# A change to a kernel

A Trainium2 kernel in raw Bass. Each change is traced through the code before it is run; then its result is given, and at the end why.

## The inputs

From the reference program:

~~~python
kernel_name = 'mk_adaln_d2_jaxref_r8_4f40ed'
~~~

The reference program's inputs, by name, type and shape:

~~~text
L0_attn_x: float32 [16, 512, 128]
L0_attn_w_attn: float32 [128, 384]
L0_attn_w_proj: float32 [128, 128]
L0_ffn_W_r: float32 [128, 128]
L0_ffn_W_k: float32 [128, 128]
L0_ffn_W_v: float32 [128, 128]
L0_ffn_mu_r: float32 [128]
L0_ffn_mu_k: float32 [128]
L0_c: float32 [16, 128]
L0_wmod: float32 [128, 768]
L1_attn_Wq: float32 [128, 128]
L1_attn_Wk: float32 [128, 128]
L1_attn_Wv: float32 [128, 128]
L1_attn_Wg: float32 [128, 128]
L1_attn_Wo: float32 [128, 128]
L1_attn_gn_w: float32 [128]
L1_attn_gn_b: float32 [128]
L1_ffn_Wqkv: float32 [384, 128]
L1_ffn_bqkv: float32 [384]
L1_ffn_Wo: float32 [128, 128]
L1_ffn_bo: float32 [128]
L1_ffn_g1: float32 [128]
L1_ffn_be1: float32 [128]
L1_ffn_g2: float32 [128]
L1_ffn_be2: float32 [128]
L1_ffn_Wg: float32 [8, 128]
L1_ffn_W1: float32 [8, 128, 512]
L1_ffn_b1: float32 [8, 512]
L1_ffn_W2: float32 [8, 512, 128]
L1_ffn_b2: float32 [8, 128]
L1_c: float32 [16, 128]
L1_wmod: float32 [128, 768]
~~~

## The kernel

This version passes the check below. Parts that the changes do not touch are left out, as marked.

~~~python
from contextlib import ExitStack
import concourse.bass as bass
from concourse import mybir
F32 = mybir.dt.float32
I32 = mybir.dt.int32
U32 = mybir.dt.uint32
ALU = mybir.AluOpType
ACT = mybir.ActivationFunctionType
AX = mybir.AxisListType
B, T, C = 16, 512, 128
P = 128
TPB = T // P
NT = B * TPB
H, D = 16, 8
EPS = 1e-5
EPS_DEN = 1e-6
GATE_MIN = 0.25
FH, FD = 4, 32
E, DF = 8, 512
FC = DF // P
SLOTS = 71
CAP = B * T + P
TO, RS, MR, XO, GO = P, P + 1, P + 2, P + 3, 2 * P + 3
ROW = 3 * P + 3
# ... lines 25 to 73 stand in the diff
                sp.dma_start(craw[0:16, :], A["L0_c"]).then_inc(s_c, 16)
                sp.dma_start(craw[16:32, :], A["L1_c"]).then_inc(s_c, 16)
                sp.dma_start(K.ident[:, :], A["k_ident"]).then_inc(ident_in, 16)
                for l in range(2):
                    sp.dma_start(wmod[l][:, :], A[f"L{l}_wmod"]).then_inc(s_mod, 16)
                for g in range(4):
# ... lines 80 to 116 stand in the diff
                pe.wait_ge(ident_in, 16)
                pe.transpose(ps[0][:, 0:32], craw[:, :], K.ident[0:32, 0:32]).then_inc(csT, 1)
                pe.wait_ge(silu_done, 1)
                pe.wait_ge(s_mod, 32)
                kinds = [(0, 0), (0, 1), (0, 3), (0, 4), (1, 0), (1, 1), (0, 2), (0, 5), (1, 2)]
                for i, (l, k) in enumerate(kinds):
                    mm = pe.matmul(ps[1][:, 16 * i:16 * i + 16], wmod[l][:, k * P:(k + 1) * P],
                                   sc[:, 16 * l:16 * l + 16], start=True, stop=True)
                mm.then_inc(mod_ps, 1)
# ... lines 126 to 206 stand in the diff
    v.tensor_tensor(K.var[:, n], m20, m21, ALU.add).then_inc(var_ready, 1)
    v.wait_ge(var_ready, 5 * part + 2)
    v.scalar_tensor_tensor(out=K.std[:, n], in0=K.diff[:, n], scalar=P / 4.0, in1=K.diff[:, n],
                           op0=ALU.mult, op1=ALU.mult).then_inc(var_ready, 1)
    v.wait_ge(var_ready, 5 * part + 3)
    v.tensor_tensor(K.var[:, n], K.var[:, n], K.std[:, n], ALU.add).then_inc(var_ready, 1)
    v.tensor_tensor(K.diff[:, n], mean0, mean1, ALU.add).then_inc(var_ready, 1)
    v.wait_ge(std_ready, part + 1)
    v.reciprocal(K.rstd[:, n], K.std[:, n]).then_inc(rstd_ready, 1)
    v.wait_ge(rstd_ready, 2 * part + 1)
    v.wait_ge(var_ready, 5 * part + 5)
    v.scalar_tensor_tensor(out=K.nmr[:, n], in0=K.diff[:, n], scalar=-0.5, in1=K.rstd[:, n],
                           op0=ALU.mult, op1=ALU.mult).then_inc(rstd_ready, 1)
def finish_stats_scalar(act, K, var_ready, std_ready, rstd_ready, part=0, n=slice(0, NT)):
    act.wait_ge(var_ready, 5 * part + 4)
    act.activation(K.std[:, n], K.var[:, n], ACT.Sqrt, bias=K.eps[:, 0:1], scale=1.0 / P).then_inc(std_ready, 1)
    act.wait_ge(rstd_ready, 2 * part + 2)
def tile_stats(v, K, x, n, done):
    v.bn_stats(K.bn[:, ds(n, 1), :].rearrange("p a f -> p (a f)"), x[:, ds(n, 1), :].rearrange("p a f -> p (a f)"))\
     .then_inc(done, 1)
def attention(nc, A, K, layer):
    J = 9 if layer == 0 else 8
# ... lines 229 to 232 left out
    K.cleared = sorted(nc.released_uncleared_semaphores)
    with ExitStack() as ctx:
        sb = lambda n, s, d=F32: ctx.enter_context(nc.sbuf_tensor(f"a{layer}_{n}", s, d))
        sem = lambda n: ctx.enter_context(nc.semaphore(f"a{layer}_{n}"))
        pb = lambda n: ctx.enter_context(nc.psum_tensor(f"a{layer}_{n}", [P, 512], F32))
        pS = [pb(f"pS{c}") for c in range(3)]
        pR, pT, pQ, pI, pO = pb("pR"), pb("pT"), pb("pQ"), pb("pI"), pb("pO")
# ... lines 240 to 242 left out
        vv = sb("vv", [P, TPB, H, J])
# ... lines 244 to 265 left out
        var_ready, std_ready, rstd_ready = sem("var"), sem("std"), sem("rstd")
        half_done, tab_in = sem("half_done"), sem("tab_in")
        xn_ready, xn_T, hT_ready = sem("xn_ready"), sem("xn_T"), sem("hT_ready")
        qkv_ps, v_ready, e_ready, qk_ready = sem("qkv_ps"), sem("v_ready"), sem("e_ready"), sem("qk_ready")
        ones_set, relu_done = sem("ones_set"), sem("relu_done")
# ... lines 271 to 274 left out
        den_done, rec_done, y_ready, y_T, yT_ready = (sem("den_done"), sem("rec_done"), sem("y_ready"),
                                                      sem("y_T"), sem("yT_ready"))
# ... lines 277 to 282 stand in the diff
        qk_free = qk_ready if layer == 0 else rope_read
        def tile(t, n):
# ... lines 285 to 342 left out
        def vec_qk(v, b, t, start=False):
            m = 4 * b + t
            pQ = bank_of(b, t, start)
            if layer == 0:
                v.wait_ge(e_ready, m + 1)
                v.wait_ge(v_ready, m + 1)
                slot_free(v, b, t)
                two = lambda a: a.rearrange("p (a f) -> p a f", a=2)
                v.scalar_tensor_tensor(out=qk[:, :, t, :], in0=two(pQ[:, 0:2 * P]), scalar=1.0,
                                       in1=two(eb[:, t % 2, :]), op0=ALU.add, op1=ALU.max).then_inc(qk_ready, 1)
            else:
                v.wait_ge(v_ready, m + 1)
                wait(v, qk_ready, 2 * b + t // 2)
                v.tensor_tensor(ra[:, t % 2, :], pQ[:, 0:2 * P], K.rope_c[:, t, :], ALU.mult).then_inc(rope_b, 1)
                pv = pQ[:, 0:2 * P].rearrange("p (g u i) -> p g u i", u=2, i=D // 2)
                rv = rb[:, t % 2, :].rearrange("p (g u i) -> p g u i", u=2, i=D // 2)
                sv = K.rope_s[:, t, :].rearrange("p (g u i) -> p g u i", u=2, i=D // 2)
                v.tensor_tensor(rv[:, :, 0, :], pv[:, :, 1, :], sv[:, :, 0, :], ALU.mult).then_inc(rope_b, 1)
                v.tensor_tensor(rv[:, :, 1, :], pv[:, :, 0, :], sv[:, :, 1, :], ALU.mult).then_inc(rope_read, 1)
# ... lines 362 to 368 left out
        def pool_kv(pool, b, u):
# ... lines 370 to 374 left out
            rows = vv[:, t:t + 2, :, :].rearrange("p t h j -> p (t h) j")
# ... lines 376 to 378 left out
        def pe_states(pe, b, t):
            n = 4 * b + t
            pe.wait_ge(kv_ready, 2 * b + t // 2 + 1)
            flat = kv[:, t, :, :, :].rearrange("p h j i -> p (h j i)")
# ... lines 383 to 409 left out
        def pe_transpose_y(pe, at, b, t):
            pe.wait_ge(y_ready, 2 * at[0] + at[1] + 1)
            evacuated(pe, b, t)
            if layer == 0:
                pe.transpose(pI[:, YT:YT + P], y[:, t % 2, :], K.ident[:, :]).then_inc(y_T, 1)
            else:
                pe.transpose(pI[:, YT:YT + P], y[:, 0, :], K.ident[:, :])
                pe.transpose(pI[:, YT + P:YT + 2 * P], y[:, 1, :], K.ident[:, :]).then_inc(y_T, 1)
# ... lines 418 to 423 stand in the diff
                mm = pe.matmul(pO[:, k * P:(k + 1) * P], yT[:, k, :], tile(K.wgate[:, 0 if layer == 0 else 2, :, :], b),
                               start=True, stop=True)
            mm.then_inc(proj_ps, 1)
# ... lines 427 to 474 left out
        def vec_sum(v, b, t):
# ... lines 476 to 478 left out
            rows = D
            if t > 0:
                v.wait_ge(inter_ready, 3 * b + t)
                rows = D + 1
# ... lines 483 to 515 left out
        def vec_y(v, b, u):
            n = 2 * b + u
            v.wait_ge(rec_done, n + 1)
            wait(v, y_T, 2 * n if layer == 0 else n)
            v.tensor_tensor(y[:, :, :].rearrange("p t (h j) -> p (t h) j", h=H),
                            nd[:, :, :, 0:D].rearrange("p t h j -> p (t h) j"),
                            rec.unsqueeze(2).to_broadcast([P, 2 * H, D]), ALU.mult).then_inc(y_ready, 1)
        def vec_residual(v, b, u):
            n = 2 * b + u
            v.wait_ge(proj_ps, n + 1)
# ... lines 526 to 531 stand in the diff
        def act_gate(act, b, slot):
            act.wait_ge(gate_ps, b + 1)
            wait(act, yT_ready, 2 * b - 4)
            act.activation(gate[slot], pT[:, :], ACT.Silu).then_inc(gate_ready, 1)
            act.preload_act_table_set("sqrt_and_others")
        def pe_gate(pe, b):
            pe.wait_ge(hT_ready, b + 1)
# ... lines 539 to 655 left out
        def vec_step(v, b, u):
            ta, tb, more = 2 * u, 2 * u + 1, known(b, 1)
            cur, last, ready = pair(b, u, 0), pair(b, u, -1), pair(b, u, -2)
            out, done = pair(b, u, -3), pair(b, u, -4)
# ... lines 660 to 737 left out
                    pool_kv(pool, *ahead)
        with nc.Block() as block:
# ... lines 740 to 747 stand in the diff
                pe_transpose_x(pe, 1)
                pe.wait_ge(v_ready, 4)
# ... lines 750 to 753 left out
                for b in range(2, B - 2):
                    pe_step(pe, b, 0)
                    pe_step(pe, b, 1)
                for b in range(B - 2, B + 2):
                    for u in range(2):
# ... lines 759 to 771 stand in the diff
                    act_gate(act, 0, 0)
# ... lines 773 to 778 stand in the diff
                        act_step(act, b, 1, 0)
                else:
                    for i in range(0, (B - 4) // 3):
# ... lines 782 to 784 left out
                for b in range(B - 2, B + 1):
                    for u in range(2):
                        act_step(act, b, u, b, ahead=False)
                if layer == 1:
# ... lines 789 to 801 stand in the diff
                for b in range(B - 1, B + 2):
                    for u in range(2):
                        vec_step(v, b, u)
                v.wait_ge(x_done, NP)
                if layer == 1:
                    v.wait_ge(x_back, 4 * 16)
                    for n in range(8):
                        tile_stats(v, K, K.X, n, bn_done)
                    v.wait_ge(bn_done, 8)
                    finish_stats_vector(v, K, var_ready, std_ready, rstd_ready, 1, slice(0, 8))
            @block.gpsimd
            def _(pool):
# ... lines 814 to 824 stand in the diff
                        pool_step(pool, b, 1, 0)
                else:
                    for i in range(0, (B - 4) // 3):
                        for k in range(3):
                            pool_step(pool, 3 * i + 2 + k, 0, 2 + k)
                            pool_step(pool, 3 * i + 2 + k, 1, 2 + k)
# ... lines 831 to 840 stand in the diff
                    for i, v in enumerate(("g1", "be1", "g2", "be2")):
                        sp.dma_start(K.rows[:, i, :], row(A["L1_ffn_" + v]).to_broadcast([P, P])).then_inc(tab_in, 16)
                    sp.dma_start(K.w1[:, :, 0:DF], A["L1_ffn_W1"].rearrange("e d f -> d e f")).then_inc(tab_in, 16)
                    sp.dma_start(K.w2[:, :, :, :], A["L1_ffn_W2"].rearrange("e (c p) f -> p e c f", p=P)).then_inc(tab_in, 16)
# ... lines 845 to 850 stand in the diff
                    for b in range(0, B - 1):
                        sp.wait_ge(x_done, 2 * b + 2)
                        sp.dma_start(by_batch[ds(b, 1), :, :, :].rearrange("o p t f -> (o p) t f"),
                                     K.X[:, ds(4 * b, 4), :]).then_inc(x_out, 16)
                    for t in range(TPB):
                        sp.wait_ge(x_done, 2 * (B - 1) + t // 2 + 1)
                        sp.dma_start(by_batch[B - 1, :, t, :], K.X[:, 4 * (B - 1) + t, :]).then_inc(x_out, 16)
# ... lines 858 to 864 left out
def token_shift_ffn(nc, A, K):
    with ExitStack() as ctx:
        sb = lambda n, s, d=F32: ctx.enter_context(nc.sbuf_tensor(f"f_{n}", s, d))
        sem = lambda n: ctx.enter_context(nc.semaphore(f"f_{n}"))
        pb = lambda n: [ctx.enter_context(nc.psum_tensor(f"f_{n}{i}", [P, 512], F32)) for i in range(2)]
        pT, pK, pR, pV = pb("pT"), pb("pK"), pb("pR"), pb("pV")
# ... lines 871 to 873 left out
        var_ready, std_ready, rstd_ready = sem("var"), sem("std"), sem("rstd")
# ... lines 875 to 882 left out
        prep_in, prep_set, rows_ps, rows_ready, prep_ps, prep_done = (
            sem("prep_in"), sem("prep_set"), sem("rows_ps"), sem("rows_ready"), sem("prep_ps"), sem("prep_done"))
        cols_ps = (pK[1], pR[1])
# ... lines 886 to 891 stand in the diff
                act.activation(xn[:, t, :], K.X[:, ds(4 * b + t, 1), :].rearrange("p a f -> p (a f)"), ACT.Identity,
                               bias=K.nmr[:, ds(4 * b + t, 1)], scale=K.rstd[:, ds(4 * b + t, 1)]).then_inc(xn_ready, 1)
        def act_h(act, b, p):
            act.wait_ge(xn_T, 4 * b + 4)
            wait(act, xr_ready, b - 1)
            act.activation(h[:, p, 1:T + 1], pT[p][:, :], ACT.Identity, bias=K.mod[:, SB0, ds(b, 1)],
                           scale=K.mod[:, CB0, ds(b, 1)]).then_inc(h_ready, 1)
# ... lines 899 to 916 left out
        def pe_kr(pe, b, p):
# ... lines 918 to 922 left out
            for t in range(TPB):
                mm = pe.matmul(pR[p][:, t * P:(t + 1) * P], xr[:, p, t * P:(t + 1) * P], K.W[:, W_RT, :],
# ... lines 925 to 944 left out
        def pe_v(pe, b, p):
            pe.wait_ge(ka_ready, b + 1)
            wait(pe, x_done, b - 1)
            for t in range(TPB):
                if t == TPB // 2:
                    pe.wait_ge(ka_half, b + 1)
                mm = pe.matmul(pV[p][:, t * P:(t + 1) * P], ka[:, p, t * P:(t + 1) * P],
                               K.wgate[:, 1, ds(b, 1), :].rearrange("p a f -> p (a f)"), start=True, stop=True)
            mm.then_inc(v_ps, 1)
        def vec_gate(v, b, p):
# ... lines 955 to 957 left out
            v.tensor_tensor(pV[p][:, :], pV[p][:, :], sg[:, p, :], ALU.mult).then_inc(vm_ready, 1)
        def vec_stats(v, b):
            for t in range(TPB):
                tile_stats(v, K, K.X, 4 * b + t, bn_done)
        def vec_residual(v, b, p):
            v.wait_ge(vm_ready, b + 1)
# ... lines 964 to 975 stand in the diff
                v.tensor_copy(b1_rows[:, k, :], pV[k][:, :]).then_inc(rows_ready, 1)
            v.tensor_copy(bo_col[:, :], cols_ps[0][:, 0:E]).then_inc(rows_ready, 1)
        def pe_columns(pe):
            pe.wait_ge(rows_ready, 3)
            for k in range(2):
                for c in range(FC):
                    pe.transpose(cols_ps[k][:, c * P:(c + 1) * P], b1_rows[:, k, c * P:(c + 1) * P], K.ident[:, :])
# ... lines 983 to 987 left out
            for i, w in enumerate((W_FQ, W_FK, W_FV)):
                mm = pe.matmul(bias_ps[i], K.W[:, w, :], bo_col[:, :], start=True, stop=True)
# ... lines 990 to 1033 left out
        def vec_step(v, s, p):
            if there(s + 1):
                vec_mix(v, s + 1, 1 - p)
            if there(s - 1):
                vec_gate(v, s - 1, 1 - p)
            if there(s - 2):
                vec_stats(v, s - 2)
            if there(s - 1):
                vec_residual(v, s - 1, 1 - p)
# ... lines 1043 to 1057 left out
        with nc.Block() as block:
# ... lines 1059 to 1073 left out
                run(act, act_step)
            @block.vector
# ... lines 1076 to 1081 stand in the diff
                run(v, vec_step, between=vec_router)
                v.wait_ge(x_done, B)
# ... lines 1084 to 1100 stand in the diff
def attend_and_route(nc, A, K, slot_row, expert):
    G = NT // 4
    left = sorted(set(nc.released_uncleared_semaphores) - set(K.cleared))
    UG, RG, VG = 7, 6, 5
    with ExitStack() as ctx:
        sb = lambda n, s, d=F32: ctx.enter_context(nc.sbuf_tensor(f"m_{n}", s, d))
        sem = lambda n: ctx.enter_context(nc.semaphore(f"m_{n}"))
        pb = lambda n: ctx.enter_context(nc.psum_tensor(f"m_{n}", [P, 512], F32))
        pT, pq, pk, pS, pO = (pb(n) for n in ("pT", "pq", "pk", "pS", "pO"))
        rows_ps = ctx.enter_context(nc.psum_tensor("m_rows_ps", [P, 3 * 512], F32))
# ... lines 1111 to 1119 left out
        U, S = sb("U", [P, 4 * UG, P]), sb("S", [P, 4 * RG, ROW])
        hT, qT = sb("hT", [P, 4 * P]), sb("qT", [P, 2, 4 * P])
        kc, kx = sb("kc", [P, 2, 4 * P]), K.kx
# ... lines 1123 to 1128 left out
        x_in = [sem(f"x_in{g}") for g in range(G)]
        stats, var_ready, std_ready, rstd_ready = sem("stats"), sem("var"), sem("std"), sem("rstd")
        xn_ready, h1_ready, h_ready = sem("xn_ready"), sem("h1_ready"), sem("h_ready")
        h_T, hT_ready, q_ps, k_ps, v_ps = sem("h_T"), sem("hT_ready"), sem("q_ps"), sem("k_ps"), sem("v_ps")
# ... lines 1133 to 1137 left out
        gate_done, xb_ready, mask_ready, lg_ready = sem("gate_done"), sem("xb_ready"), sem("mask_ready"), sem("lg_ready")
        before, ones, steps = (sb(n, [P, P]) for n in ("before", "ones", "steps"))
        tie, caps, ids = sb("tie", [P, E]), sb("caps", [P, E]), sb("ids", [P, NT])
        c8, ubn = K.c8, sb("ubn", [P, 4, 6])
        uln, umv, pick, raw = sb("uln", [P, 8]), sb("umv", [P, 16, 2]), sb("pick", [P, 8, E]), sb("raw", [P, 16, E])
# ... lines 1143 to 1154 left out
        chain, hot_ready, pos_ps, pos_read, dest_ready = (sem("chain"), sem("hot_ready"), sem("pos_ps"), sem("pos_read"),
# ... lines 1156 to 1158 left out
        ones_set, pads_out, pads_ready = sem("ones_set"), sem("pads_out"), sem("pads_ready")
        gate_in = [sem(f"gate_in{i}") for i in range(RG)]
        xb_in, rows_out = [sem(f"xb_in{i}") for i in range(RG)], [sem(f"rows_out{i}") for i in range(RG)]
        flat = lambda t: t[:, :, :].rearrange("p a b -> p (a b)")
# ... lines 1163 to 1210 left out
        def pe_T(pe, g):
            pe.wait_ge(h_ready, g + 1)
            wait(pe, hT_ready, g)
            for t in range(4):
                mm = pe.transpose(pT[:, t * P:(t + 1) * P], U[:, 4 * (g % UG) + t, :], K.ident[:, :])
# ... lines 1216 to 1226 left out
        def pe_v(pe, g):
# ... lines 1228 to 1231 left out
            for t in range(4):
                mm = pe.matmul(pv[:, t, :], hT[:, t * P:(t + 1) * P], K.wv[:, :], start=True, stop=True)
# ... lines 1234 to 1478 left out
        def x_stats(v, s):
            for g in x_groups.get(s, []):
                if g >= 4:
                    v.wait_ge(x_in[g], 16)
                for n in range(4 * g, 4 * g + 4):
                    tile_stats(v, K, K.X, n, stats)
        def vec_step(v, s, link):
            if there(s - 2):
                vec_u(v, s - 2)
                vec_logits(v, s - 2)
                vec_stats(v, s - 2)
            if even(s - 5) and s < G:
                vec_dest(v, link, (s - 5) // 2)
            if there(s):
                vec_max(v, s)
                vec_shift(v, s)
            if there(s - 2):
                vec_var(v, s - 2)
            x_stats(v, s)
            if s in PARTS:
                v.wait_ge(stats, 4 * (PARTS[s][2] - 2))
                vec_x_var(v, *part_of(s))
            if even(s - 4) and s < G:
                vec_choose(v, link, (s - 4) // 2)
            if there(s):
                vec_total(v, s)
                vec_reciprocal(v, s)
                vec_probs(v, s)
                vec_transpose(v, s)
            if s in PARTS:
                vec_x_offset(v, *part_of(s))
            if s == G or s == G + 1:
                vec_dest(v, link, s - 10)
            if G - 1 <= s <= G + 1:
                vec_choose(v, link, s - 9)
            if s == G + 1:
                vec_dest(v, link, s - 9)
# ... lines 1516 to 1545 left out
        def run(e, step, before={}):
# ... lines 1547 to 1594 left out
                def link(ins):
                    count[0] += 1
                    ins.then_inc(chain, 1)
                    v.wait_ge(chain, count[0])
# ... lines 1599 to 1639 left out
def run_experts(nc, A, K, slot_row, expert, out):
    ROWS = 20
    with ExitStack() as ctx:
        sb = lambda n, s, d=F32: ctx.enter_context(nc.sbuf_tensor(f"x_{n}", s, d))
        sem = lambda n: ctx.enter_context(nc.semaphore(f"x_{n}"))
        pb = lambda n: ctx.enter_context(nc.psum_tensor(f"x_{n}", [P, 512], F32))
        pT, pA, pB, pZ = ([pb(f"{n}{i}") for i in range(2)] for n in ("pT", "pA", "pB", "pZ"))
# ... lines 1647 to 1770 left out
        def pool_places(pool, r):
            n, at = min(4, SLOTS - 4 * r), 4 * r % ROWS
# ... lines 1773 to 1892 left out
def build(nc, A, out):
    K = Kept()
    with ExitStack() as ctx:
        sb = lambda n, s, d=F32: ctx.enter_context(nc.sbuf_tensor(n, s, d))
        sem = lambda n: ctx.enter_context(nc.semaphore(n))
        K.X = sb("X", [P, NT, P])
        K.bn, K.diff, K.var, K.std = sb("bn", [P, NT, 6]), sb("diff", [P, NT]), sb("var", [P, NT]), sb("std", [P, NT])
        K.rstd, K.nmr, K.eps = sb("rstd", [P, NT]), sb("nmr", [P, NT]), sb("eps", [P, 1])
        K.ident, K.utri = sb("ident", [P, P]), sb("utri", [P, P])
        K.W = sb("W", [P, 11, P])
        K.wg8, K.cols, K.mod, K.tab = sb("wg8", [P, E]), sb("cols", [P, 10]), sb("mod", [P, 6, B]), sb("tab", [P, 3, P])
        K.gw = sb("gw", [P, P])
        K.bo, K.rows, K.mask = sb("bo", [P, P]), sb("rows", [P, 4, P]), sb("mask", [2, P + 32])
        K.kx, K.ax = sb("kx", [P, 2, FH, 4 * P]), sb("ax", [P, 2, 4, 4 * P])
# ... lines 1907 to 1912 stand in the diff
            K.wqkv0, K.wo1, K.cmat = sb2("wqkv0", [P, 3 * P]), sb2("wo1", [P, P]), sb2("cmat", [P, P])
            K.blk = sb2("blk", [P, H, 9])
            K.rope_c, K.rope_s = sb2("rope_c", [P, TPB, 2 * P]), sb2("rope_s", [P, TPB, 2 * P])
# ... lines 1916 to 1928 left out
def kernel(**inputs):
# ... lines 1930 to 1933 left out
    arrays, A = {}, {}
    for name in _INS:
        a = np.ascontiguousarray(inputs[name])
        arrays[f"in_{name}_dram"] = a
        A[name] = nc.dram_tensor(f"in_{name}_dram", a.shape, mybir.dt.from_np(a.dtype), kind="ExternalInput").ap()
    for name, a in constants().items():
        arrays[f"in_{name}_dram"] = a
        A[name] = nc.dram_tensor(f"in_{name}_dram", a.shape, mybir.dt.from_np(a.dtype), kind="ExternalInput").ap()
    A["xs"] = nc.dram_tensor("xs", (B * T, C), F32, kind="Internal").ap()
    A["ys"] = nc.dram_tensor("ys", (E * CAP + (SLOTS - NT) * P, ROW), F32, kind="Internal").ap()
# ... lines 1944 to 1947 left out
~~~

## The check

Each version is built for the chip and then run in the instruction-level simulator with its race detector on. The run must end, and the outputs must be finite and agree with the reference within bounds. A version can fail by a data race, a semaphore race, a deadlock, NaN or inf, wrong values, a read of memory that it has not written, or a refusal by the build. The simulator fills memory that was never written with NaN and refuses most reads of bytes that still belong to an earlier tile.

## Change 1, to the kernel above

~~~diff
--- before.py
+++ after.py
@@ -25,49 +25,41 @@
 NEG = -2.0 ** 100
 PE_ = P + E
 ds = bass.ds
-W_PROJT, W_RT, W_KT, W_Q1, W_K1, W_V1, W_G1, W_FQ, W_FK, W_FV, W_FO = range(11)
+W_VT, W_RT, W_KT, W_Q1, W_K1, W_V1, W_G1, W_FQ, W_FK, W_FV, W_FO = range(11)
 SA0, CA0, SB0, CB0, SA1, CA1 = range(6)
 MU_R, MU_K, GN_W, GN_B, BQ, BK, BV, G1, BE1, BVO = range(10)
 def wait(e, sem, value):
     if isinstance(value, int) and value <= 0:
         return
     e.wait_ge(sem, value)
+def clamp(v, link, out, x, tmp):
+    link(v.scalar_tensor_tensor(out=tmp[0], in0=x, scalar=-1.0, in1=x, op0=ALU.mult, op1=ALU.max))
+    link(v.tensor_scalar(tmp[1], x, 0.0, 2.0, ALU.is_ge, ALU.mult))
+    link(v.tensor_scalar(tmp[0], tmp[0], GATE_MIN, None, ALU.max))
+    link(v.scalar_tensor_tensor(out=out, in0=tmp[1], scalar=-1.0, in1=tmp[0], op0=ALU.add, op1=ALU.mult))
+def linked(v, chain):
+    count = [0]
+    def link(ins):
+        count[0] += 1
+        ins.then_inc(chain, 1)
+        v.wait_ge(chain, count[0])
+    return link
 def prologue(nc, A, K):
     with ExitStack() as ctx:
         sb = lambda n, s, d=F32: ctx.enter_context(nc.sbuf_tensor(n, s, d))
         sem = lambda n: ctx.enter_context(nc.semaphore(n))
-        ps = [ctx.enter_context(nc.psum_tensor(f"p0_{i}", [P, 512], F32)) for i in range(8)]
+        ps = [ctx.enter_context(nc.psum_tensor(f"p0_{i}", [P, 512], F32)) for i in range(3)]
         craw = sb("craw", [32, P])
         wmod = [sb(f"wmod{l}", [P, 6 * P]) for l in range(2)]
-        raw = sb("raw", [P, 12, P])
-        raw8 = sb("raw8", [E, P])
         sc = sb("sc", [P, 32])
         sc_rep = sb("sc_rep", [P, 8, 16])
-        gates = sb("gates", [P, 3, 16])
-        bv_rep = sb("bv_rep", [P, P])
-        bo_row = sb("bo_row", [P, P])
-        diag = sb("diag", [P, 2, 4, P])
-        ct = [sb(f"ct{i}", [P, P]) for i in range(3)]
+        gates = sb("gates", [P, 48])
         cg = [sb(f"cg{i}", [P, 48]) for i in range(3)]
-        s_c, s_w, s_v, s_tab, s_mod = sem("s_c"), sem("s_w"), sem("s_v"), sem("s_tab"), sem("s_mod")
+        s_c, s_mod, ident_in = sem("s_c"), sem("s_mod"), sem("ident_in")
         silu_done, crep, csT = sem("silu_done"), sem("crep"), sem("csT")
-        mod_ps, mod_done, gate_done = sem("mod_ps"), sem("mod_done"), sem("gate_done")
-        chain, tab_ps = sem("chain0"), sem("tab_ps")
-        wt_ps, wt_done = sem("wt_ps"), sem("wt_done")
-        diag_vec, diag_pool, wg_ps, wg_done = sem("diag_vec"), sem("diag_pool"), sem("wg_ps"), sem("wg_done")
-        bo_ps, vrep, zset, stats = sem("bo_ps"), sem("vrep"), sem("zset"), sem("stats0")
-        ident_in = sem("ident_in")
-        col = lambda v: v.rearrange("(p a) -> p a", a=1)
-        row = lambda v: v.rearrange("(a n) -> a n", a=1)
-        raws = [A["L0_attn_w_proj"], A["L0_ffn_W_r"], A["L0_ffn_W_k"], A["L1_attn_Wq"], A["L1_attn_Wk"],
-                A["L1_attn_Wv"], A["L1_attn_Wg"], A["L1_ffn_Wqkv"][0:P, :], A["L1_ffn_Wqkv"][P:2 * P, :],
-                A["L1_ffn_Wqkv"][2 * P:3 * P, :], A["L1_ffn_Wo"], A["L0_ffn_W_v"]]
-        def diagonals(e, g, done):
-            if g >= 2:
-                e.wait_ge(wg_ps, g - 1)
-            e.tensor_tensor(diag[:, g % 2, :, :], K.ident[:, :].unsqueeze(1).to_broadcast([P, 4, P]),
-                            gates[:, g // 4, 4 * (g % 4):4 * (g % 4) + 4].unsqueeze(2).to_broadcast([P, 4, P]),
-                            ALU.mult).then_inc(done, 1)
+        mod_ps, mod_done, tab_ps, tab_done = sem("mod_ps"), sem("mod_done"), sem("tab_ps"), sem("tab_done")
+        gate_made, gT_ps, gT_ready = sem("gate_made"), sem("gT_ps"), sem("gT_ready")
+        chain, zset, stats = sem("chain0"), sem("zset"), sem("stats0")
         with nc.Block() as block:
             @block.sync
             def _(sp):
@@ -80,37 +72,21 @@
                     sp.dma_start(K.X[:, 16 * g:16 * g + 16, :],
                                  A["L0_attn_x"].rearrange("b (t p) f -> p (b t) f", p=P)[:, 16 * g:16 * g + 16, :])\
                       .then_inc(K.x_in[g], 16)
-                sp.wait_ge(s_v, 10 * 16)
-                sp.wait_ge(s_tab, 3 * 16)
             @block.scalar
             def _(act):
-                weights = [(raw[:, i, :], w) for i, w in enumerate(raws)]
-                weights += [(raw8[:, :], A["L1_ffn_Wg"]), (K.wo1[:, :], A["L1_attn_Wo"]), (K.cmat[:, :], A["k_centre"])]
-                for to, w in weights[0:8]:
-                    act.dma_start(to, w).then_inc(s_w, 16)
+                act.dma_start(K.wqkv0[:, :], A["L0_attn_w_attn"]).then_inc(K.qkv_in, 16)
+                act.dma_start(K.utri[:, :], A["k_utri"]).then_inc(K.utri_in, 16)
+                act.dma_start(K.blk[:, :, :], A["k_blk"].rearrange("p (h j) -> p h j", h=H)).then_inc(K.blk_in, 16)
                 act.wait_ge(csT, 1)
                 act.activation(sc[:, :], ps[0][:, 0:32], ACT.Silu).then_inc(silu_done, 1)
-                for to, w in weights[8:]:
-                    act.dma_start(to, w).then_inc(s_w, 16)
-                act.dma_start(K.wqkv0[:, :], A["L0_attn_w_attn"]).then_inc(s_tab, 16)
-                act.dma_start(K.utri[:, :], A["k_utri"]).then_inc(s_tab, 16)
-                act.dma_start(K.blk[:, :, :], A["k_blk"].rearrange("p (h j) -> p h j", h=H)).then_inc(s_tab, 16)
-                vecs = [A["L0_ffn_mu_r"], A["L0_ffn_mu_k"], A["L1_attn_gn_w"], A["L1_attn_gn_b"],
-                        A["L1_ffn_bqkv"][0:P], A["L1_ffn_bqkv"][P:2 * P], A["L1_ffn_bqkv"][2 * P:3 * P], A["L1_ffn_g1"], A["L1_ffn_be1"]]
-                for i, v in enumerate(vecs):
-                    act.dma_start(K.cols[:, i:i + 1], col(v)).then_inc(s_v, 16)
-                act.dma_start(bo_row[:, :], row(A["L1_ffn_bo"]).to_broadcast([P, P])).then_inc(s_v, 16)
-                for g in range(3):
-                    n = min(4, 11 - 4 * g)
-                    act.wait_ge(wt_ps, g + 1)
-                    act.activation(K.W[:, 4 * g:4 * g + n, :].rearrange("p a b -> p (a b)"), ps[2 + g][:, 0:n * P],
-                                   ACT.Copy).then_inc(wt_done, 1)
-                act.wait_ge(wt_ps, 4)
-                act.activation(K.wg8[:, :], ps[5][:, 0:E], ACT.Copy).then_inc(wt_done, 1)
-                for g in range(12):
-                    act.wait_ge(wg_ps, g + 1)
-                    act.activation(K.wgate[:, g // 4, 4 * (g % 4):4 * (g % 4) + 4, :].rearrange("p a b -> p (a b)"),
-                                   ps[6 + g % 2][:, :], ACT.Copy).then_inc(wg_done, 1)
+                raws = [A["L0_attn_w_proj"], A["L0_ffn_W_r"], A["L0_ffn_W_k"], A["L1_attn_Wq"], A["L1_attn_Wk"],
+                        A["L1_attn_Wv"], A["L1_attn_Wg"], A["L1_ffn_Wqkv"][0:P, :], A["L1_ffn_Wqkv"][P:2 * P, :],
+                        A["L1_ffn_Wqkv"][2 * P:3 * P, :], A["L1_ffn_Wo"], A["L0_ffn_W_v"], A["L1_attn_Wo"]]
+                for i, w in enumerate(raws):
+                    act.dma_start(K.raw(i), w).then_inc(K.raw_in, 16)
+                act.dma_start(K.raw8, A["L1_ffn_Wg"]).then_inc(K.raw_in, 16)
+                act.dma_start(K.cmat[:, :], A["k_centre"]).then_inc(K.raw_in, 16)
+                act.preload_act_table_set("sqrt_and_others")
             @block.tensor
             def _(pe):
                 pe.wait_ge(s_c, 32)
@@ -126,81 +102,36 @@
                 pe.wait_ge(crep, 1)
                 pe.matmul(ps[0][:, 0:3 * P], sc_rep[:, :, :].rearrange("p a b -> p (a b)"),
                           wmod[1][:, 3 * P:6 * P], start=True, stop=True).then_inc(tab_ps, 1)
-                pe.wait_ge(s_w, 15 * 16)
-                for i in range(11):
-                    o = ps[2 + i // 4][:, (i % 4) * P:(i % 4 + 1) * P]
-                    if i == W_V1:
-                        mm = pe.matmul(o, raw[:, i, :], K.cmat[:, :], start=True, stop=True)
-                    else:
-                        mm = pe.transpose(o, raw[:, i, :], K.ident[:, :])
-                    if i % 4 == 3 or i == 10:
-                        mm.then_inc(wt_ps, 1)
-                pe.transpose(ps[5][:, 0:E], raw8[:, :], K.ident[0:E, 0:E]).then_inc(wt_ps, 1)
-                pe.wait_ge(wt_done, 4)
-                lhs = [K.W[:, W_PROJT, :], raw[:, 11, :], K.wo1[:, :]]
-                for g in range(12):
-                    if g == 0:
-                        pe.wait_ge(diag_vec, 1)
-                    else:
-                        pe.wait_ge(diag_pool, g)
-                    if g >= 2:
-                        pe.wait_ge(wg_done, g - 1)
-                    for j in range(4):
-                        mm = pe.matmul(ps[6 + g % 2][:, j * P:(j + 1) * P], lhs[g // 4], diag[:, g % 2, j, :],
-                                       start=True, stop=True)
-                    mm.then_inc(wg_ps, 1)
-                pe.wait_ge(vrep, 1)
-                pe.matmul(ps[5][:, P:2 * P], bv_rep[:, :], K.W[:, W_FO, :], start=True, stop=True).then_inc(bo_ps, 1)
+                pe.wait_ge(gate_made, 1)
+                pe.transpose(ps[2][0:48, 0:P], gates[:, :], K.ident[:, :]).then_inc(gT_ps, 1)
             @block.gpsimd
             def _(pool):
                 pool.memset(K.eps[:, :], EPS).then_inc(zset, 1)
-                pool.memset(K.kx[:, :, :, :], 0.0).then_inc(zset, 1)
                 pool.memset(K.ax[:, :, :, :], 0.0).then_inc(zset, 1)
-                pool.wait_ge(diag_vec, 1)
-                for g in range(1, 12):
-                    diagonals(pool, g, diag_pool)
+                pool.wait_ge(gT_ready, 1)
+                pool.dma_start(A["xs"][0:48, :], K.gT).then_inc(K.gate_out, 16)
             @block.vector
             def _(v):
-                count = [0]
-                def link(ins):
-                    count[0] += 1
-                    ins.then_inc(chain, 1)
-                    v.wait_ge(chain, count[0])
-                def clamp(out, x, tmp):
-                    link(v.scalar_tensor_tensor(out=tmp[0], in0=x, scalar=-1.0, in1=x, op0=ALU.mult, op1=ALU.max))
-                    link(v.tensor_scalar(tmp[1], x, 0.0, 2.0, ALU.is_ge, ALU.mult))
-                    link(v.tensor_scalar(tmp[0], tmp[0], GATE_MIN, None, ALU.max))
-                    link(v.scalar_tensor_tensor(out=out, in0=tmp[1], scalar=-1.0, in1=tmp[0],
-                                                op0=ALU.add, op1=ALU.mult))
-                def x_stats(n):
-                    if n % 16 == 0:
-                        v.wait_ge(K.x_in[n // 16], 16)
-                    tile_stats(v, K, K.X, n, stats)
+                link = linked(v, chain)
                 v.wait_ge(silu_done, 1)
                 v.tensor_copy(sc_rep[:, :, :], sc[:, 16:32].unsqueeze(1).to_broadcast([P, 8, 16])).then_inc(crep, 1)
                 v.wait_ge(mod_ps, 1)
                 link(v.tensor_copy(cg[2][:, :], ps[1][:, 96:144]))
                 v.tensor_copy(K.mod[:, :, :].rearrange("p k b -> p (k b)"), ps[1][:, 0:96]).then_inc(mod_done, 1)
-                clamp(gates[:, :, :].rearrange("p k b -> p (k b)"), cg[2][:, :], [cg[0][:, :], cg[1][:, :]])
-                diagonals(v, 0, diag_vec)
+                clamp(v, link, gates[:, :], cg[2][:, :], [cg[0][:, :], cg[1][:, :]])
                 v.wait_ge(mod_done, 1)
-                for k in (CA0, CB0, CA1):
-                    link(v.tensor_scalar(K.mod[:, k, :], K.mod[:, k, :], 1.0, None, ALU.add))
-                for n in range(32):
-                    x_stats(n)
-                v.wait_ge(s_v, 10 * 16)
-                v.tensor_copy(bv_rep[:, :], K.cols[:, BV:BV + 1].to_broadcast([P, P])).then_inc(vrep, 1)
-                for n in range(32, 48):
-                    x_stats(n)
+                v.tensor_scalar(K.mod[:, CA0, :], K.mod[:, CA0, :], 1.0, None, ALU.add).then_inc(gate_made, 1)
+                v.tensor_scalar(K.mod[:, CB0, :], K.mod[:, CB0, :], 1.0, None, ALU.add).then_inc(mod_done, 1)
+                v.tensor_scalar(K.mod[:, CA1, :], K.mod[:, CA1, :], 1.0, None, ALU.add).then_inc(mod_done, 1)
+                v.wait_ge(gT_ps, 1)
+                v.tensor_copy(K.gT, ps[2][0:48, 0:P]).then_inc(gT_ready, 1)
+                v.wait_ge(K.x_in[0], 16)
+                for n in range(16):
+                    tile_stats(v, K, K.X, n, stats)
                 v.wait_ge(tab_ps, 1)
-                link(v.tensor_copy(K.tab[:, 0, :], ps[0][:, 0:P]))
-                link(v.tensor_scalar(K.tab[:, 1, :], ps[0][:, P:2 * P], 1.0, None, ALU.add))
-                link(v.tensor_copy(ct[2][:, :], ps[0][:, 2 * P:3 * P]))
-                clamp(K.tab[:, 2, :], ct[2][:, :], [ct[0][:, :], ct[1][:, :]])
-                for n in range(48, NT):
-                    x_stats(n)
-                v.wait_ge(bo_ps, 1)
-                link(v.tensor_tensor(K.bo[:, :], ps[5][:, P:2 * P], bo_row[:, :], ALU.add))
+                v.tensor_copy(K.tab[:, 0, :], ps[0][:, 0:P]).then_inc(tab_done, 1)
+                v.tensor_scalar(K.tab[:, 1, :], ps[0][:, P:2 * P], 1.0, None, ALU.add).then_inc(tab_done, 1)
+                v.tensor_copy(K.tab[:, 2, :], ps[0][:, 2 * P:3 * P]).then_inc(tab_done, 1)
 def finish_stats_vector(v, K, var_ready, std_ready, rstd_ready, part=0, n=slice(0, NT)):
     mean0, m20, mean1, m21 = (K.bn[:, n, i] for i in (1, 2, 4, 5))
     v.tensor_tensor(K.diff[:, n], mean0, mean1, ALU.subtract).then_inc(var_ready, 1)
@@ -277,6 +208,9 @@
         aff_done, sq_done, var_done, sd_done = sem("aff_done"), sem("sq_done"), sem("var_done"), sem("sd_done")
         proj_ps, x_done, bn_done, x_out = sem("proj_ps"), sem("x_done"), sem("bn_done"), sem("x_out")
         gw_ready, x_back = sem("gw_ready"), sem("x_back")
+        rest_rep, vecs_in, wgate_ready = sem("rest_rep"), sem("vecs_in"), sem("wgate_ready")
+        wt_ps, wt_done, late_stats, tab_chain, kx_set = (sem("wt_ps"), sem("wt_done"), sem("late_stats"), sem("tab_chain"),
+                                                         sem("kx_set"))
         QT = H * J
         YT = QT + P
         yT_read = yT_ready if layer == 0 else aff_done
@@ -418,6 +352,8 @@
         def pe_project(pe, b, u):
             n = 2 * b + u
             pe.wait_ge(yT_ready, 2 * n + 2 if layer == 0 else n + 1)
+            if n == 0:
+                pe.wait_ge(wgate_ready, 1)
             wait(pe, x_done, n)
             pe.wait_ge(y_ready, min(n + 2, NP) if isinstance(b, int) else n + 2)
             for k in range(2):
@@ -526,6 +462,38 @@
             wait(v, x_done, n)
             x = K.X[:, ds(4 * b + 2 * u, 2), :].rearrange("p a f -> p (a f)")
             v.tensor_tensor(x, pO[:, 0:2 * P], x, ALU.add).then_inc(x_done, 1)
+        def pe_weights(pe):
+            pe.wait_ge(K.raw_in, 15 * 16)
+            for i in range(1, 11):
+                o = pS[(i - 1) // 4][:, (i - 1) % 4 * P:(i - 1) % 4 * P + P]
+                if i == W_V1:
+                    mm = pe.matmul(o, K.raw(i), K.cmat[:, :], start=True, stop=True)
+                else:
+                    mm = pe.transpose(o, K.raw(i), K.ident[:, :])
+                if i in (4, 8):
+                    mm.then_inc(wt_ps, 1)
+            pe.transpose(pS[2][:, 2 * P:3 * P], K.raw(11), K.ident[:, :])
+            pe.transpose(pS[2][:, 3 * P:4 * P], K.raw(12), K.ident[:, :]).then_inc(wt_ps, 1)
+            pe.wait_ge(hT_ready, 1)
+            pe.transpose(pT[:, 0:E], K.raw8, K.ident[0:E, 0:E]).then_inc(wt_ps, 1)
+        def act_weights(act):
+            flat = lambda w: w.rearrange("p a b -> p (a b)")
+            for g, (to, at) in enumerate(((flat(K.W[:, 1:5, :]), pS[0][:, :]), (flat(K.W[:, 5:9, :]), pS[1][:, :]),
+                                          (flat(K.W[:, 9:11, :]), pS[2][:, 0:2 * P]), (K.W[:, W_VT, :], pS[2][:, 2 * P:3 * P]),
+                                          (K.wo1[:, :], pS[2][:, 3 * P:4 * P]), (K.wg8[:, :], pT[:, 0:E]))):
+                act.wait_ge(wt_ps, (1, 2, 3, 3, 3, 4)[g])
+                act.activation(to, at, ACT.Copy).then_inc(wt_done, 1)
+        def pool_wgate(pool, l, w):
+            g = K.wgate[:, l, :, :]
+            pool.tensor_tensor(g, g, w.unsqueeze(1).to_broadcast([P, B, P]), ALU.mult).then_inc(wgate_ready, 1)
+        def read_gates(e, l0, l1, done):
+            rows = A["xs"][16 * l0:16 * l1, :].rearrange("(a r) f -> a (r f)", a=1).to_broadcast([P, 16 * P * (l1 - l0)])
+            e.dma_start(K.wgate[:, l0:l1, :, :].rearrange("p l b f -> p (l b f)"), rows).then_inc(done, 16)
+        def vec_late_stats(v, n0, n1):
+            for n in range(n0, n1):
+                if n % 16 == 0:
+                    v.wait_ge(K.x_in[n // 16], 16)
+                tile_stats(v, K, K.X, n, late_stats)
         def vec_stats(v, b, u, k):
             v.wait_ge(x_done, 2 * b + u + 1)
             tile_stats(v, K, K.X, 4 * b + 2 * u + k, bn_done)
@@ -740,8 +708,14 @@
             @block.tensor
             def _(pe):
                 pe_transpose_x(pe, 0)
+                if layer == 0:
+                    pe.wait_ge(K.qkv_in, 16)
                 for t in range(TPB):
                     pe_qkv(pe, 0, t, start=True)
+                if layer == 0:
+                    pe_weights(pe)
+                    pe.wait_ge(K.utri_in, 16)
+                    pe.wait_ge(wt_done, 6)
                 if layer == 1:
                     pe_gate(pe, 0)
                 pe_states(pe, 0, 0)
@@ -759,13 +733,17 @@
                         pe_step(pe, b, u)
             @block.scalar
             def _(act):
-                finish_stats_scalar(act, K, var_ready, std_ready, rstd_ready)
+                finish_stats_scalar(act, K, var_ready, std_ready, rstd_ready, 0, slice(0, 16 if layer == 0 else NT))
+                if layer == 0:
+                    act.preload_act_table_set("exp_and_others")
                 act.wait_ge(ones_set, 1)
                 for t in range(TPB):
                     act_normalise(act, 0, t)
                 act_modulate(act, 0)
                 for t in range(TPB):
                     act_qkv(act, 0, t, start=True)
+                if layer == 0:
+                    act_weights(act)
                 for t in range(TPB):
                     act_normalise(act, 1, t)
                 if layer == 1:
@@ -773,6 +751,8 @@
                 for b in range(2):
                     for u in range(2):
                         act_step(act, b, u, b)
+                        if layer == 0 and b == 0 and u == 0:
+                            finish_stats_scalar(act, K, var_ready, std_ready, rstd_ready, 1, slice(16, NT))
                 if layer == 0:
                     for b in range(2, B - 2):
                         act_step(act, b, 0, 0)
@@ -789,13 +769,32 @@
                     finish_stats_scalar(act, K, var_ready, std_ready, rstd_ready, 1, slice(0, 8))
             @block.vector
             def _(v):
-                v.memset(vv[:, :, :, :], 1.0).then_inc(ones_set, 1)
-                finish_stats_vector(v, K, var_ready, std_ready, rstd_ready)
-                for t in range(TPB):
-                    vec_qk(v, 0, t, start=True)
-                for b in range(2):
-                    for u in range(2):
-                        vec_step(v, b, u)
+                if layer == 0:
+                    finish_stats_vector(v, K, var_ready, std_ready, rstd_ready, 0, slice(0, 16))
+                    vec_late_stats(v, 16, 40)
+                    vec_qk(v, 0, 0, start=True)
+                    vec_qk(v, 0, 1, start=True)
+                    vec_late_stats(v, 40, 42)
+                    vec_qk(v, 0, 2, start=True)
+                    vec_late_stats(v, 42, 44)
+                    vec_qk(v, 0, 3, start=True)
+                    vec_late_stats(v, 44, NT)
+                    v.wait_ge(K.blk_in, 16)
+                    vec_step(v, 0, 0)
+                    v.wait_ge(late_stats, NT - 16)
+                    finish_stats_vector(v, K, var_ready, std_ready, rstd_ready, 1, slice(16, NT))
+                    vec_step(v, 0, 1)
+                    clamp(v, linked(v, tab_chain), K.tab[:, 2, :], K.tab[:, 2, :], K.tmp)
+                    vec_step(v, 1, 0)
+                    vec_step(v, 1, 1)
+                else:
+                    v.memset(vv[:, :, :, :], 1.0).then_inc(ones_set, 1)
+                    finish_stats_vector(v, K, var_ready, std_ready, rstd_ready)
+                    for t in range(TPB):
+                        vec_qk(v, 0, t, start=True)
+                    for b in range(2):
+                        for u in range(2):
+                            vec_step(v, b, u)
                 for b in range(2, B - 1):
                     vec_step(v, b, 0)
                     vec_step(v, b, 1)
@@ -814,11 +813,20 @@
                 if layer == 1:
                     clear_semaphores(pool, K.cleared)
                     pool.tensor_tensor(K.gw[:, :], K.rows[:, 2, :], K.tab[:, 2, :], ALU.mult).then_inc(gw_ready, 1)
+                    pool_wgate(pool, 2, K.wo1[:, :])
                     pool_rope(pool, 0, 0)
+                if layer == 0:
+                    pool.memset(vv[:, :, :, :], 1.0).then_inc(ones_set, 1)
+                    pool.wait_ge(K.gate_out, 16)
+                    read_gates(pool, 0, 1, K.gate_rep)
                 pool_kv(pool, 0, 0)
                 for b in range(2):
                     for u in range(2):
                         pool_step(pool, b, u, b)
+                        if layer == 0 and b == 0 and u == 0:
+                            pool.wait_ge(K.raw_in, 15 * 16)
+                            pool.wait_ge(K.gate_rep, 16)
+                            pool_wgate(pool, 0, K.raw(0))
                 if layer == 0:
                     for b in range(2, B - 2):
                         pool_step(pool, b, 0, 0)
@@ -831,10 +839,24 @@
                 for b in range(B - 2, B + 2):
                     for u in range(2):
                         pool_step(pool, b, u, b)
+                if layer == 0:
+                    pool.wait_ge(wt_done, 6)
+                    pool.wait_ge(rest_rep, 16)
+                    pool_wgate(pool, 1, K.W[:, W_VT, :])
+                    pool.wait_ge(tab_chain, 4)
+                    pool.wait_ge(wgate_ready, 1)
+                    pool.memset(K.kx[:, :, :, :], 0.0).then_inc(kx_set, 1)
             @block.sync
             def _(sp):
                 if layer == 0:
                     row = lambda v: v.rearrange("(a n) -> a n", a=1)
+                    col = lambda v: v.rearrange("(p a) -> p a", a=1)
+                    sp.wait_ge(K.gate_out, 16)
+                    read_gates(sp, 1, 3, rest_rep)
+                    vecs = [A["L0_ffn_mu_r"], A["L0_ffn_mu_k"], A["L1_attn_gn_w"], A["L1_attn_gn_b"],
+                            A["L1_ffn_bqkv"][0:P], A["L1_ffn_bqkv"][P:2 * P], A["L1_ffn_bqkv"][2 * P:3 * P], A["L1_ffn_g1"], A["L1_ffn_be1"]]
+                    for i, v in enumerate(vecs):
+                        sp.dma_start(K.cols[:, i:i + 1], col(v)).then_inc(vecs_in, 16)
                     sp.dma_start(K.rope_c[:, :, :], A["k_rope_c"].rearrange("(t p) n -> p t n", p=P)).then_inc(tab_in, 16)
                     sp.dma_start(K.rope_s[:, :, :], A["k_rope_s"].rearrange("(t p) n -> p t n", p=P)).then_inc(tab_in, 16)
                     sp.dma_start(K.mask[:, :], A["k_mask"]).then_inc(tab_in, 16)
@@ -845,6 +867,8 @@
                     sp.dma_start(K.w1[:, :, DF + FC:], A["L1_ffn_b2"].rearrange("(a e) f -> a e f", a=1)
                                  .to_broadcast([P, E, P])).then_inc(tab_in, 16)
                     sp.wait_ge(tab_in, 10 * 16)
+                    sp.wait_ge(vecs_in, 9 * 16)
+                    sp.wait_ge(rest_rep, 16)
                 if layer == 1:
                     by_batch = A["xs"].rearrange("(t p b) f -> b p t f", p=P, t=TPB)
                     by_group = A["xs"].rearrange("(g n p) f -> g p n f", p=P, n=4)
@@ -886,6 +910,8 @@
         b1_ps, wgc_ps, c8_ps = pV[0][:, 0:E * FC], pV[0][:, 32:32 + E], pV[0][:, 40:40 + E]
         bias_ps = [pV[0][:, 48 + E * i:48 + E * i + E] for i in range(3)]
         wo_ps, router_o = pV[0][:, P:2 * P], pV[1][:, 0:E]
+        bv_rep, bo_row = sb("bv_rep", [P, P]), sb("bo_row", [P, P])
+        bo_in, bo_ps, bo_ready = sem("bo_in"), sem("bo_ps"), sem("bo_ready")
         def act_normalise(act, b):
             for t in range(TPB):
                 wait(act, xn_T, 4 * b - 3 + t)
@@ -964,12 +990,19 @@
             x = K.X[:, ds(4 * b, 4), :].rearrange("p a f -> p (a f)")
             v.tensor_tensor(x, pV[p][:, :], x, ALU.add).then_inc(x_done, 1)
         def pe_rows(pe):
-            pe.wait_ge(prep_set, 2)
+            pe.wait_ge(prep_set, 1)
+            pe.matmul(pR[0][:, 0:P], bv_rep[:, :], K.W[:, W_FO, :], start=True, stop=True).then_inc(bo_ps, 1)
+            pe.wait_ge(prep_set, 3)
             for e in range(E):
                 at = 32 * (e % 4)
                 pe.matmul(pV[e // 4][at:at + 32, :], be1[:, 0:32], K.w1[:, e, 0:DF], start=True, stop=True,
                                skip_group_check=True)
+            pe.wait_ge(bo_ready, 1)
             pe.transpose(cols_ps[0][:, 0:P], K.bo[:, :], K.ident[:, :]).then_inc(rows_ps, 1)
+        def vec_offset(v):
+            v.wait_ge(bo_ps, 1)
+            v.wait_ge(bo_in, 16)
+            v.tensor_tensor(K.bo[:, :], pR[0][:, 0:P], bo_row[:, :], ALU.add).then_inc(bo_ready, 1)
         def vec_rows(v):
             v.wait_ge(rows_ps, 1)
             for k in range(2):
@@ -1076,6 +1109,7 @@
             def _(v):
                 v.memset(h[:, :, 0:1], 0.0).then_inc(col_zero, 1)
                 finish_stats_vector(v, K, var_ready, std_ready, rstd_ready)
+                vec_offset(v)
                 vec_rows(v)
                 vec_mix(v, 0, 0)
                 vec_columns(v)
@@ -1084,17 +1118,20 @@
                 vec_stats(v, B - 1)
             @block.gpsimd
             def _(pool):
+                pool.tensor_copy(bv_rep[:, :], K.cols[:, BV:BV + 1].to_broadcast([P, P])).then_inc(prep_set, 1)
                 pool.tensor_copy(be1[:, :], K.cols[:, BE1:BE1 + 1].to_broadcast([P, P])).then_inc(prep_set, 1)
                 pool.tensor_scalar(wg1[:, :], K.wg8[:, :], K.cols[:, G1:G1 + 1], None, ALU.mult).then_inc(prep_set, 1)
                 b2 = K.w1[:, :, DF + FC:]
                 pool.wait_ge(rstd_ready, 2)
                 pool.tensor_tensor(b2, b2, K.rows[:, 1, :].unsqueeze(1).to_broadcast([P, E, P]), ALU.add).then_inc(b2_done, 1)
+                pool.wait_ge(bo_ready, 1)
                 pool.tensor_tensor(K.tab[:, 0, :], K.tab[:, 0, :], K.bo[:, :], ALU.add).then_inc(b2_done, 1)
                 pool.wait_ge(col_zero, 1)
                 pool_diff(pool, 0, 0)
                 run(pool, pool_step)
             @block.sync
             def _(sp):
+                sp.dma_start(bo_row[:, :], A["L1_ffn_bo"].rearrange("(a n) -> a n", a=1).to_broadcast([P, P])).then_inc(bo_in, 16)
                 sp.dma_start(mean[:, :], A["k_mean"]).then_inc(prep_in, 16)
                 sp.dma_start(b1_raw[:, :], A["L1_ffn_b1"].rearrange("e (c p) -> (e c) p", p=P)).then_inc(prep_in, 16)
                 sp.wait_ge(prep_in, 2 * 16)
@@ -1907,6 +1944,12 @@
         K.wv, K.wo, K.c8 = sb("wv", [P, PE_]), sb("wo", [P, PE_]), sb("c8", [P, E])
         K.w1, K.w2 = sb("w1", [P, E, DF + FC + P]), sb("w2", [P, E, FC, P])
         K.x_in = [sem(f"x_in{g}") for g in range(4)]
+        K.qkv_in, K.utri_in, K.blk_in, K.raw_in = sem("qkv_in"), sem("utri_in"), sem("blk_in"), sem("raw_in")
+        K.gate_out, K.gate_rep = sem("gate_out"), sem("gate_rep")
+        scratch = K.kx[:, :, :, :].rearrange("p a h s -> p (a h s)")
+        K.raw = lambda i: scratch[:, i * P:(i + 1) * P]
+        K.raw8, K.gT = scratch[0:E, 13 * P:14 * P], scratch[0:48, 14 * P:15 * P]
+        K.tmp = [scratch[:, i * P:(i + 1) * P] for i in (15, 16)]
         with ExitStack() as early:
             sb2 = lambda n, s, d=F32: early.enter_context(nc.sbuf_tensor(n, s, d))
             K.wgate = sb2("wgate", [P, 3, B, P])
~~~

### Trace

1. Hunks in order.
- Constants and helpers: `W_PROJT` becomes `W_VT` (index 0); `clamp` and `linked` become module functions.
- Prologue: three PSUM banks instead of eight, new semaphores `gate_made`, `gT_ps`, `gT_ready`, `tab_done`. Weights go to `K.raw(i)`, gates are transposed into `K.gT` and sent to `A["xs"][0:48, :]`. The diagonal matmuls, weight transposes, offset and statistics of tiles 16..63 leave.
- Attention: `pe_weights`, `act_weights`, `pool_wgate`, `read_gates`, `vec_late_stats`, eight semaphores; uses `pS[0..2]`, `pT`, `K.wgate`, `K.kx`.
- FFN: `bv_rep`, `bo_row`, three semaphores, a matmul into `pR[0]`, `vec_offset`.
- Build: six semaphores and views of `K.kx`.

2. Does the scratch fit? `K.kx` is [P, 2, 4, 512], 4096 fp32 columns, 32 blocks of 128. `raw(0..12)`, `raw8` at 13, `gT` at 14 and `tmp` at 15 and 16 are disjoint. The removed prologue memset of `kx` no longer collides; `K.ax` is separate.

3. Prologue gates. Vector copies `ps[1][:, 96:144]`, and every `clamp` instruction is followed by a wait on `chain`. Only then does the `CA0` add raise `gate_made`, so PE's transpose reads finished gates. Output `ps[2][0:48, 0:P]` is copied to `K.gT` (48 partitions) after `gT_ps`, and Pool sends it after `gT_ready`. `mod_done` is waited at 1 before its two later increments are issued. The three `ps` indices 0, 1, 2 exist.

4. Is the gate algebra the same? `xs` row 16l+b, column f holds `gates[f, 16l+b]`; the broadcast puts it in `wgate[p, l, b, f]`. The old product was `lhsT[n, m]*g[n]` at (m, n). Slot 0 had the transposed projection, so `raw(0)[m, n]*g[n]` agrees. Slots 1 and 2 had untransposed `L0_ffn_W_v` and `L1_attn_Wo`; the new operands are their transposes, `W_VT` and `wo1`. All three agree.

5. DRAM order. Pool and SP both run `wait_ge(K.gate_out, 16)` before `read_gates`. The Trainium skill says the full completion count means all the data has landed, and 16 is that count here. The reads close with `gate_rep` (Pool) and `rest_rep` (SP and Pool) in layer 0, before layer 1 stores `xs`.

6. Weight transfers: thirteen in `raws`, plus `raw8`, plus `cmat`, give fifteen, so 15*16 = 240 is exact. `pe_weights` puts i=1..4 in `pS[0]`, 5..8 in `pS[1]`, 9 and 10 in the first half of `pS[2]`, then 11 and 12 in its last quarters. `wt_ps` reaches 1, 2, 3, 4, and ACT's waits (1, 2, 3, 3, 3, 4) match. Bank `pS[2]` is only read after its last write. `W_V1` = 5 keeps its centring matmul.

7. Could `pT` still be in use when `raw8` is transposed into it? `pe.wait_ge(hT_ready, 1)` follows ACT's read for batch 0. PE's next write there is `pe_transpose_x(pe, 1)`, behind `pe.wait_ge(wt_done, 6)`.

8. Could `pS` still be in use from `pe_qkv(pe, 0, t, start=True)`? The start banks come from `bank_of`, which is left out. If they included `pS`, PE would overwrite before `vec_qk` reads, as `pe_weights` prints no wait on `qk_ready`. The printed lines do not decide it. States after the weights are safe by `wt_done`.

9. Moved readiness waits: PE waits `qkv_in` before `pe_qkv`, and `utri_in` before states. Vector waits `blk_in` before its first step. Whether another engine reads `blk` earlier is in left-out lines. `vv`'s memset is on Pool in layer 0, and ACT waits `ones_set`.

10. Statistics: tiles 0..15 finish in the prologue. `vec_late_stats` runs 16..39, 40..41, 42..43, 44..63 and meets n=16, 32 and 48, each with its `x_in` wait; 48 increments match `NT - 16`. Part 1 uses `var_ready` 7, 8, 9, 10, `std_ready` 2, `rstd_ready` 3 and 4, in line with five, one and two increments per part. Tiles of batches 0..3 lie in part 0.

11. Can part 1 deadlock? Vector reaches it after `vec_step(v, 0, 0)`, ACT after `act_step(act, 0, 0)`. ACT waits for `var_ready` 9, then Vector waits for `std_ready` 2. A cycle needs one engine's step (0,0) to depend on the other's step (0,1); no printed line shows that. Pool's `pool_wgate(pool, 0, ...)` follows `pool_step` (0,0) and waits only on DMA, so `pe_project`'s `wgate_ready` wait can be met.

12. When is `kx` cleared? Pool waits `wt_done` 6 (PE's reads of raw 1..12 and `raw8`), `gate_out` earlier (`gT`), `tab_chain` 4 (`tmp`), and `wgate_ready` 1 (its own read of raw 0). `K.tab[:, 2, :]` as both input and output of `clamp` is safe: only its fourth instruction writes it.

13. `cols`: nine vectors, in index order 0..8, are awaited as 9*16 by SP before the FFN reads them. In layer 1, `pool_wgate(pool, 2, ...)` reads `wo1` and gates completed in layer 0.

14. FFN: Pool's `prep_set` counts 1 (`bv_rep`), 2, 3; PE's waits 1 and 3 fit. `vec_offset` reads `pR[0]` after `bo_ps` and `bo_in`, then raises `bo_ready`; PE and Pool wait on it before reading `K.bo`. PE cannot reach `pe_kr` on `pR[0]` before that, and `cols_ps` uses other banks. The space growth is 1 KiB per partition; the semaphores grow by a net 17 before layer 1's clear.

15. The forecast is a pass. The riskiest new access is `pe_weights` writing `pS`; its later reuse is closed by `pe.wait_ge(wt_done, 6)`, while its first write rests on the left-out `bank_of`. Should that fail, a data race would come first. Counts, layouts and lifetimes otherwise close.

Verdict before the run: it passes the check (chance of passing: 66 in 100).

### Result

The version passed the check. It also gave the right result on a Trainium2 chip.

## Why change 1 passed

A near version failed with a data race:

~~~text
RaceCondition: Single-core race (core 0)
READ(kx) without proper synchronization with prior op WRITE(kx) that updates raw_in to 16, but this READ only waited on raw_in >= 0. The prior op is SDMA packets on HWDGE queue of Activation (qActDynamicHW) engines 0,1,2,3,4,5,6,7,8,9,10,11,12,13,14,15 (#3 on engine 0).
Prior Instruction I-68 : ACT DMACopy out=[dt.float32@kx_set:[[4096, 128], [1, 128]]] in=[dt.float32@in_L0_attn_w_proj_dram_set:[[128, 128], [1, 128]]] queue=qActDynamicHW mode=Copy oob_is_err=True cce_op=AluOpType.bypass single_packet=False ant_dge_precooked=True  update:S[raw_in]+=16
[cut]
~~~

From that version to this one:

~~~diff
--- before.py
+++ after.py
@@ -209,5 +209,5 @@
         proj_ps, x_done, bn_done, x_out = sem("proj_ps"), sem("x_done"), sem("bn_done"), sem("x_out")
         gw_ready, x_back = sem("gw_ready"), sem("x_back")
-        gate_rep, rest_rep, vecs_in, wgate_ready = sem("gate_rep"), sem("rest_rep"), sem("vecs_in"), sem("wgate_ready")
+        rest_rep, vecs_in, wgate_ready = sem("rest_rep"), sem("vecs_in"), sem("wgate_ready")
         wt_ps, wt_done, late_stats, tab_chain, kx_set = (sem("wt_ps"), sem("wt_done"), sem("late_stats"), sem("tab_chain"),
                                                          sem("kx_set"))
@@ -819,5 +819,5 @@
                     pool.memset(vv[:, :, :, :], 1.0).then_inc(ones_set, 1)
                     pool.wait_ge(K.gate_out, 16)
-                    read_gates(pool, 0, 1, gate_rep)
+                    read_gates(pool, 0, 1, K.gate_rep)
                 pool_kv(pool, 0, 0)
                 for b in range(2):
@@ -825,5 +825,6 @@
                         pool_step(pool, b, u, b)
                         if layer == 0 and b == 0 and u == 0:
-                            pool.wait_ge(gate_rep, 16)
+                            pool.wait_ge(K.raw_in, 15 * 16)
+                            pool.wait_ge(K.gate_rep, 16)
                             pool_wgate(pool, 0, K.raw(0))
                 if layer == 0:
@@ -1945,5 +1946,5 @@
         K.x_in = [sem(f"x_in{g}") for g in range(4)]
         K.qkv_in, K.utri_in, K.blk_in, K.raw_in = sem("qkv_in"), sem("utri_in"), sem("blk_in"), sem("raw_in")
-        K.gate_out = sem("gate_out")
+        K.gate_out, K.gate_rep = sem("gate_out"), sem("gate_rep")
         scratch = K.kx[:, :, :, :].rearrange("p a h s -> p (a h s)")
         K.raw = lambda i: scratch[:, i * P:(i + 1) * P]
~~~

The easiest place to break is Pool's read of `K.raw(0)` in `pool_wgate(pool, 0, K.raw(0))`. The activation queue fills that block with `act.dma_start(K.raw(i), w).then_inc(K.raw_in, 16)` and these transfers are no longer awaited in the prologue, where PE used to hold `pe.wait_ge(s_w, 15 * 16)`. PE's new wait in `pe_weights` covers PE, and its reads are blocks 1 to 12 and `K.raw8`. `pe_weights` never touches block 0.

`pool.wait_ge(K.raw_in, 15 * 16)` closes this on Pool itself. Thirteen weights, `K.raw8` and `K.cmat` make fifteen transfers, so 240 is the full total. The Trainium skill's DMA page says only the full count proves landing and that transfers sharing a semaphore blur smaller values.

The near version had only `gate_rep`, which follows the gates through `xs` and says nothing of the weights. Its message names I-68, the `L0_attn_w_proj` write of columns 0 to 127 of `kx`, and a read that "only waited on raw_in >= 0". The reader's id is cut, but `pool_wgate` is the only printed reader of block 0, and the repair puts the `raw_in` wait before that call. The diff also moves `gate_rep` from the attention function to `build`; the message names `raw_in`, not `gate_rep`. Its chip behaviour was not run. The rule comes from the message and that page.

The trace in hindsight. The forecast was right. The pass was reached without the decisive pairing: step 6 counted 240 for PE, step 11 said Pool's product "waits only on DMA", and step 12 mentioned Pool's read of raw 0, yet none tied that read to `pool.wait_ge(K.raw_in, 15 * 16)`. Step 15 ranked `pe_weights` writing `pS` as riskiest instead. Step 8 (start banks), step 9 (other readers of `blk`) and part of step 11 rested on left-out lines. The simulator run reports no race on the start banks or `blk`, and no deadlock at the second statistics part; the chip run gave the right result.

To carry over. When loads are moved so that they outlive the block that used to wait for them, check each engine that reads the buffer, block by block, for its own ordered path to the full completion count; another engine's wait alone does not cover it, nor here did Pool's wait on `gate_rep`.
